# A change to a kernel

A Trainium2 kernel in raw Bass. Each change is traced through the code before it is run; then its result is given, and at the end why.

## The inputs

From the reference program:

~~~python
kernel_name = 'mk_macaron_d1_jaxref_r4_1d248c'
_drawn_inputs = setup_inputs
def setup_inputs(seed: int=0):
    np.random.seed(seed)
    _w = jnp.asarray
    def _L0_attn_setup():
        import jax, jax.numpy as jnp
        import numpy as np
        import math
        B, S, D = (4, 512, 256)
        H = 16
        HD = D // H
        DL = 64
        LAMBDA_DECAY = 0.01
        key = jax.random.key(seed)
        ks = jax.random.split(key, 8)
        sc = lambda fan_in: 1.0 / math.sqrt(fan_in)
        return {'x': jax.random.normal(ks[0], (B, S, D), dtype=jnp.float32), 'W_q': jax.random.normal(ks[1], (D, D), dtype=jnp.float32) * sc(D), 'W_k': jax.random.normal(ks[2], (D, D), dtype=jnp.float32) * sc(D), 'W_v': jax.random.normal(ks[3], (D, D), dtype=jnp.float32) * sc(D), 'W_o': jax.random.normal(ks[4], (D, D), dtype=jnp.float32) * sc(D), 'W_down_kv': jax.random.normal(ks[5], (D, DL), dtype=jnp.float32) * sc(D), 'W_up_k': jax.random.normal(ks[6], (DL, D), dtype=jnp.float32) * sc(DL), 'W_up_v': jax.random.normal(ks[7], (DL, D), dtype=jnp.float32) * sc(DL)}
    _L0_attn_in = _L0_attn_setup()
    def _L0_ffn_setup():
        import jax, jax.numpy as jnp
        import numpy as np
        EMBED = 256
        NUM_EXPERTS = 8
        TOP_K = 2
        key = jax.random.key(seed)
        ks = jax.random.split(key, 6)
        scale = EMBED ** (-0.5)
        return {'x': jax.random.normal(ks[0], (4, 1024, EMBED), jnp.float32), 'router_w': jax.random.normal(ks[1], (EMBED, NUM_EXPERTS), jnp.float32) * scale, 'router_b': jnp.zeros((NUM_EXPERTS,), jnp.float32), 'we_gate': jax.random.normal(ks[2], (NUM_EXPERTS, EMBED, EMBED), jnp.float32) * scale, 'we_up': jax.random.normal(ks[3], (NUM_EXPERTS, EMBED, EMBED), jnp.float32) * scale, 'we_down': jax.random.normal(ks[4], (NUM_EXPERTS, EMBED, EMBED), jnp.float32) * scale}
    _L0_ffn_in = _L0_ffn_setup()
    _d = {'L0_attn_x': _L0_attn_in['x'], 'L0_attn_W_q': _L0_attn_in['W_q'], 'L0_attn_W_k': _L0_attn_in['W_k'], 'L0_attn_W_v': _L0_attn_in['W_v'], 'L0_attn_W_o': _L0_attn_in['W_o'], 'L0_attn_W_down_kv': _L0_attn_in['W_down_kv'], 'L0_attn_W_up_k': _L0_attn_in['W_up_k'], 'L0_attn_W_up_v': _L0_attn_in['W_up_v'], 'L0_ffn_router_w': _L0_ffn_in['router_w'], 'L0_ffn_router_b': _L0_ffn_in['router_b'], 'L0_ffn_we_gate': _L0_ffn_in['we_gate'], 'L0_ffn_we_up': _L0_ffn_in['we_up'], 'L0_ffn_we_down': _L0_ffn_in['we_down']}
    _x0 = _d['L0_attn_x']
    _d['L0_attn_x'] = jax.random.normal(jax.random.fold_in(jax.random.key(seed), 1), (16, 1024, 256), dtype=_x0.dtype)
    del _x0
    return _d
def setup_inputs(seed=0):
    import zlib
    import numpy as np
    out = dict(_drawn_inputs(seed))
    spreads = {'L0_ffn_router_b': (0.0, 0.1)}
    factors = {}
    for name, (base, spread) in spreads.items():
        noise = np.random.default_rng([zlib.crc32(name.encode()), seed]).standard_normal(out[name].shape)
        drawn = base * np.exp(spread * noise) if base else spread * noise
        out[name] = jnp.asarray(drawn.astype(out[name].dtype))
    for name, factor in factors.items():
        out[name] = (out[name] * factor).astype(out[name].dtype)
    return out
~~~

## The kernel

This version passes the check below. Parts that the changes do not touch are left out, as marked.

~~~python
import concourse.bass as bass
from concourse import mybir
from contextlib import ExitStack
import numpy as np
F32 = mybir.dt.float32
BF16 = mybir.dt.bfloat16
F32R = mybir.dt.float32r
I32 = mybir.dt.int32
U32 = mybir.dt.uint32
ACT = mybir.ActivationFunctionType
ALU = mybir.AluOpType
AX = mybir.AxisListType
D = 256
S = 1024
H = 16
HD = 16
DL = 64
E = 8
B = 16
# ... lines 20 to 27 left out
        self.engine, self.met = engine, {}
    def wait_ge(self, sem, n):
        if n > self.met.get(id(sem), 0):
            self.met[id(sem)] = n
            self.engine.wait_ge(sem, n)
class Signal:
    def __init__(self, sem, base):
        self.sem, self.base = sem, base
    def at(self, n):
        return self.sem, (self.base + n if n > 0 else 0)
class Signals:
    def __init__(self, nc, ctx):
        self.nc, self.ctx, self.sems, self.value = nc, ctx, {}, {}
    def new(self, name, total):
        if name not in self.sems:
            self.sems[name] = self.ctx.enter_context(self.nc.semaphore(name))
            self.value[name] = 0
        s = Signal(self.sems[name], self.value[name])
        self.value[name] += total
        return s
    def ring(self, name, totals):
        return [self.new(f"{name}{i}", n) for i, n in enumerate(totals)]
# ... lines 50 to 53 left out
        self.sem, self.n = sem, 0
    def end(self, instruction):
        instruction.then_inc(self.sem, 1)
        self.n += 1
        return self.sem, self.n
def fence(w, ends):
    for sem, n in ends:
# ... lines 61 to 71 left out
            def sb(name, shape):
                return hold.enter_context(nc.sbuf_tensor("rt_" + name, shape, F32))
            self.P, self.EX, self.M = sb("P", [128, NT, 2]), sb("EX", [128, NT, 2]), sb("M", [128, NT, 2])
            self.first, self.fin = sb("first", [128, self.NR]), sb("fin", [128, self.NR])
class Moe:
    XB, Z, NX, NYB, CBF = 8, 4, 8, 6, 3
    def __init__(self, nc, sig, NT, xin, out, xs, ys, cst, w, begin, tag, tables=None, routes=None):
        self.nc, self.NT, self.NG, self.xs, self.ys = nc, NT, NT // 4, xs, ys
        self.cst, self.wt, self.tables, self.routed = cst, w, tables, routes is not None
# ... lines 81 to 90 left out
        def sb(name, shape, dt=F32):
            return ctx.enter_context(nc.sbuf_tensor(tag + name, shape, dt))
# ... lines 93 to 95 left out
        self.ident = sb("ident", [128, 128])
# ... lines 97 to 126 left out
        self.loaded = sig.new("m_loaded", 16 * (3 if self.routed else 8))
# ... lines 128 to 190 left out
    def sync(self, e, w):
# ... lines 192 to 196 left out
        if not self.routed:
            self.load_consts(e)
            for dst, src in ((self.trif[:], self.cst["tri"]), (self.rw[:], self.wt["rw"].rearrange("(k p) n -> p k n", p=128)),
                             (self.rb[:], self.wt["rb"].rearrange("(o n) -> o n", o=1).to_broadcast([128, E]))):
                e.dma_start(dst, src).then_inc(self.loaded.sem, 16)
# ... lines 202 to 231 left out
        def combine(j):
            for kind, g, _half in self.events.get(j, ()):
                z = g % self.CBF
                if kind == "store":
                    w.wait_ge(*self.added.at(g + 1))
                    e.dma_start(self.ov[g], self.Xc[:, z]).then_inc(self.o_out[z].sem, 16)
                if kind == "fetch":
                    fence(w, self.begin_rows)
                    w.wait_ge(*self.o_out[z].at(16 * (g // self.CBF)))
# ... lines 241 to 245 left out
        for j in range(NB + 2):
# ... lines 247 to 249 left out
            if j == 12 and self.tables:
                w.wait_ge(*self.rows.at(1))
                e.dma_start(self.tables[0], self.yi[:]).then_inc(self.loaded.sem, 16)
                w.wait_ge(*self.gates.at(1))
                e.dma_start(self.tables[1], self.G[:]).then_inc(self.loaded.sem, 16)
# ... lines 255 to 259 left out
    def load_consts(self, e):
        for dst, src in ((self.ident[:], self.cst["ident"]), (self.misc[:], self.cst["misc"]),
                         (self.jf[:], self.cst["jf"].to_broadcast([self.NR, NBLK]))):
            e.dma_start(dst, src).then_inc(self.loaded.sem, 16)
# ... lines 264 to 272 left out
    def tensor(self, e, w, bank):
        NG, NB, Z = self.NG, self.NB, self.Z
        fence(w, self.begin)
        w.wait_ge(*self.loaded.at(48 if self.routed else 96))
# ... lines 277 to 352 left out
    def scalar(self, e, w, bank):
        NG, NB, Z = self.NG, self.NB, self.Z
        fence(w, self.begin)
        for g in range(0 if self.routed else NG + 4):
            if 0 <= (i := g - 2) < NG:
                for k in range(2):
                    w.wait_ge(*self.x_turned.at(2 * i + k + 1))
                    w.wait_ge(*self.logits.at(i - Z + 1))
                    e.activation(self.xT[:, i % Z, k, :], bank[2 * (i % 2) + k], ACT.Copy).then_inc(self.xT_full.sem, 1)
# ... lines 362 to 366 left out
        def split_x(j):
            w.wait_ge(*self.xg_turned.at(j + 1))
            w.wait_ge(*self.gu_done.at(j - 2))
            e.activation(self.xgT[:, j % 3, 0], bank[j % 2][:, 0:256], ACT.Copy).then_inc(self.xg_hi.sem, 1)
# ... lines 371 to 374 left out
        for j in range(NB + 2):
# ... lines 376 to 379 left out
            if 1 <= j < NB + 1:
# ... lines 381 to 383 left out
                e.activation(self.hT[:, i % 2, 0], bank[4 + i % 2][:, 0:256], ACT.Copy).then_inc(self.h_hi.sem, 1)
# ... lines 385 to 389 left out
            if j >= 2:
# ... lines 391 to 393 left out
                e.activation(self.yb[:, i % self.NYB], bank[6 + i % 2][:, 0:D], ACT.Copy).then_inc(self.y_copied.sem, 1)
    def weight_hi(self, e, w, i):
        w.wait_ge(*self.w_in[i % 4].at(16 * (i // 4 + 1)))
        e.activation(self.shares[i][1][0], self.wst[:, i % 4], ACT.Copy).then_inc(self.w_hi.sem, 1)
    def vector(self, e, w, bank, own):
# ... lines 399 to 402 left out
        w.wait_ge(*self.loaded.at(48 if self.routed else 96))
# ... lines 404 to 411 left out
        for g in range(0 if self.routed else NG + 4):
# ... lines 413 to 435 left out
            if 0 <= (i := g - 3) < NG:
                z = i % Z
                w.wait_ge(*self.logits.at(i + 1))
                e.tensor_tensor(self.lg[:, z], bank[4 + i % 2][:, 0:32].rearrange("p (t e) -> p t e", t=4),
                                self.rb[:].rearrange("p (o e) -> p o e", o=1).to_broadcast([128, 4, E]), ALU.add).then_inc(self.lg_taken.sem, 1)
# ... lines 441 to 474 left out
            if g < NG:
                z, xb = g % Z, g % self.XB
                w.wait_ge(*self.x_in[xb].at(16 * (g // self.XB + 1)))
# ... lines 478 to 537 left out
        for j in range(NB + 2):
            if j < NB:
                w.wait_ge(*self.silu.at(j + 1))
                w.wait_ge(*self.h_turned.at(j - 1))
                e.tensor_tensor(self.hb[:, j % 2], self.sg[:, j % 2], bank[2 + j % 2][:, 256:512], ALU.mult).then_inc(self.h_done.sem, 1)
# ... lines 543 to 551 left out
            if j >= 2:
                i = j - 2
                w.wait_ge(*self.y_copied.at(i + 1))
                e.tensor_tensor(self.yb[:, i % self.NYB], bank[6 + i % 2][:, D:2 * D], self.yb[:, i % self.NYB], ALU.add).then_inc(self.y_taken.sem, 1)
# ... lines 556 to 566 left out
    def weights_of(self, e, w, own):
# ... lines 568 to 574 left out
        e.tensor_tensor(G[:, :, 1], G[:, :, 1], G[:, :, 0], ALU.mult).then_inc(self.gates.sem, 1)
# ... lines 576 to 626 left out
class Attention:
    NS, NP, LEAD, DIAG = 3, 4, 4, 7
    ORDER = (0, 1, 2, 3, 7, 4, 5, 6)
    def __init__(self, nc, sig, x0, ys, tables, x1, x2, parts, mdram, xs, routes, cst, w, begin):
        self.xs, self.routes = xs, routes
# ... lines 632 to 637 stand in the diff
            return ctx.enter_context(nc.sbuf_tensor("at_" + name, shape, dt))
        self.qst, self.kst = sb("qst", [99, 2 * NS, 2, S], BF16), sb("kst", [99, 2 * NS, 2, S], BF16)
        self.P, self.Sd = sb("P", [128, NP, S]), sb("Sd", [128, 4, 8, 128])
        self.V = sb("V", [128, 2, 8, H, 17])
# ... lines 642 to 650 stand in the diff
        self.wq, self.wk, self.wo = sb("wq", [128, 2, D]), sb("wk", [128, 2, D]), sb("wo", [128, 2, D])
        self.wd, self.wuk, self.wuv = sb("wd", [128, 2, DL]), sb("wuk", [128, D]), sb("wuv", [128, D])
        self.wv = self.Ou[:, 0].rearrange("p (k d) -> p k d", k=2)
        self.wT = self.ob[:, 0]
        self.wkv = sb("wkv", [128, 2, DL])
# ... lines 656 to 671 left out
        self.yib, self.gab = sb("yib", [128, 8, 2], U32), sb("gab", [128, 8, 2])
        self.rows = self.xT[:].rearrange("p k (t d) -> p (k t) d", d=D)
        self.rows2 = self.P[:, 0:2].rearrange("p a (r d) -> p (a r) d", d=D)
# ... lines 675 to 681 stand in the diff
        self.m_out, self.parts_out = sig.new("a_m_out", 16 * NPAIR), sig.ring("a_parts_out", [96 * 4 * B] * 2)
        self.stacked = sig.ring("a_stacked", [144 * n for n in shares_of(NPAIR, NS)])
        self.m_rows = sig.ring("a_m_rows", [64 * n for n in shares_of(NPAIR, NS)])
        self.res_in, self.res_out = sig.ring("a_res_in", [32 * B] * 2), sig.ring("a_res_out", [32 * B] * 2)
        self.ones_set, self.v_ones, self.v_zero = (sig.new("a_" + n, 1) for n in ("ones_set", "v_ones", "v_zero"))
        self.w_ready = sig.new("a_w_ready", 2)
# ... lines 688 to 698 stand in the diff
        self.r_scattered = sig.ring("a_r_scattered", [64 * 2 * B] * 2)
    def order(self):
        NPAIR, LEAD = self.NPAIR, self.LEAD
        yield from (("weight", 0), ("weight", 1), ("weight", 2))
        yield from (i for i in self.gather_order(0) if i)
        gather, units = [(b, self.gather_order(b)) for b in range(1, B)], [(b, self.unit_order(b)) for b in range(1, B)]
        begun, late, outs, route, after, split, pads = {0}, [], [], [], [], None, []
# ... lines 706 to 723 left out
        for item in self.unit_order(0):
# ... lines 725 to 728 left out
        for s in range(-8 - LEAD, 8 * NPAIR + 2):
# ... lines 730 to 738 left out
            turn = (p, kb) if 0 <= s < 8 * NPAIR else None
# ... lines 740 to 765 left out
            for _ in range(2 if s < 48 else 1):
                if gather and gather[0][0] - 1 in begun:
                    yield from advance(gather)
                if units and s >= 64 * units[0][0] - 76 and not (gather and gather[0][0] <= units[0][0]):
                    for item in advance(units):
                        yield item
                        if item[0] == "project" and item[2] == 3:
                            begun.add(item[1])
            if 0 < s <= 8 * NPAIR:
                wp, wk = divmod(s - 1, 8)
                yield ("W", wp, wk)
# ... lines 777 to 782 stand in the diff
            item for i in range(24) for item in ((("share_in", i + 3),) if i < 21 else ()) + (("share", i), None)])
        def share():
            for item in shares:
# ... lines 786 to 793 stand in the diff
                yield from share()
        yield from (item for item in shares if item)
# ... lines 796 to 816 left out
        for ch in range(2):
# ... lines 818 to 820 left out
    def unit_order(self, b):
        yield from (("latent", b), None)
        if not b:
            for i in range(0, 8, 2):
# ... lines 825 to 828 left out
                if i == 2:
                    yield from (("values", 0, t2) for t2 in (0, 2, 1, 3))
            return
        for i in range(8):
            yield ("project", b, i)
            if i >= 4:
                yield ("values", b, self.beside(i))
            yield from (None, ("cast", b, i, 0), None, ("rest", b, i, 0))
            if i:
                yield ("send", b, i - 1)
# ... lines 839 to 858 stand in the diff
        yield from do(1, "r_stats", "r_newton", "r_center")
        yield from do(0, "r_logits")
        yield from (("out", b, 3), ("store", b, 3))
        yield from do(1, "r_turn")
        yield from do(0, "r_pick")
        yield from do(2, "r_stats", "r_newton", "r_center")
        for t2 in range(4):
# ... lines 866 to 869 left out
            if t2 < 2:
                yield from do(t2 + 2, "r_turn")
            if t2 == 0:
                yield from do(3, "r_stats", "r_newton", "r_center")
            yield from do(t2, "r_rank", "r_place")
    def route_order(self, b, t2):
        for kind, n in (("r_stats", 1), ("r_newton", 1), ("r_center", 2), ("r_turn", 3), ("r_logits", 2), ("r_pick", 2), ("r_rank", 3), ("r_place", 2)):
            yield from (*[None] * n, (kind, b, t2))
# ... lines 878 to 890 stand in the diff
                for hh in (1, 0):
                    for qh in range(2):
                        self.unit["T", p, kb, hh, qh] = len(self.unit)
# ... lines 894 to 912 left out
    def full(self, *item):
        return self.filled.at(self.unit[item] + 1)
    def result(self, *item):
        return self.taken.at(self.unit[item] + 1)
    def m_parts(self, p):
        return self.s_taken("mturn", p)
    def s_full(self, *item):
        return self.s_filled.at(self.s_unit[item] + 1)
    def s_taken(self, *item):
        return self.s_read.at(self.s_unit[item] + 1)
# ... lines 923 to 944 left out
    def sync(self, e, w):
        NS, wt, cst = self.NS, self.w, self.cst
        w.wait_ge(*self.before.loaded.at(128))
        self.load_tables(e, 0)
        fence(w, self.begin)
        def fold(a):
            return a.rearrange("(k p) n -> p k n", p=128)
        self.load_tokens(e, 0)
# ... lines 953 to 962 stand in the diff
                if b:
                    w.wait_ge(*self.full("turn", b - 1, 1, 1))
# ... lines 965 to 971 left out
            if kind == "send":
                b, i = at
                of, hf, ch = self.projection(b, i)
# ... lines 975 to 982 left out
            if kind == "stack":
# ... lines 984 to 989 left out
                src, done = self.parts[b % 2], self.stacked[s].sem
                h = 2 * (p % 8)
                qd, kd = self.qst[:, 2 * s:2 * s + 2], self.kst[:, 2 * s:2 * s + 2]
                for c, (r0, r1) in enumerate(((0, 3), (3, 5), (5, 6))):
                    for r in range(r0, r1):
# ... lines 995 to 1000 stand in the diff
                w.wait_ge(*self.m_parts(p))
                e.dma_start(self.mdram[z].rearrange("c h t q -> (h t) c q"), self.mp[:, z]).then_inc(self.m_out.sem, 16)
                w.wait_ge(*self.m_out.at(16 * (p + 1)))
                for hh in (1, 0):
                    for v in range(2):
                        e.dma_start(self.qst[96:99, 2 * s + hh, v, :], self.mdram[z, :, hh].rearrange("c t q -> c (t q)")).then_inc(self.m_rows[s].sem, 16)
            if kind == "next":
                w.wait_ge(*self.weighed.at(8 * self.NPAIR))
                w.wait_ge(*self.x1_out.at(16 * B))
# ... lines 1010 to 1018 left out
            if kind == "res":
                b, t2 = at
                w.wait_ge(*self.x1_out.at(16 * (b + 1)))
                if 4 * b + t2 >= 2:
                    w.wait_ge(*self.s_taken("out", (4 * b + t2 - 2) // 4, (t2 - 2) % 4))
                e.dma_start(self.res[:, t2 % 2].rearrange("p (t d) -> p t d", t=2),
                            self.x1[b, 256 * t2:256 * t2 + 256].rearrange("(t p) d -> p t d", p=128)).then_inc(self.res_in[t2 % 2].sem, 16)
            if kind == "store":
                b, t2 = at
                w.wait_ge(*self.s_taken("out", b, t2))
                e.dma_start(self.x2[b, 256 * t2:256 * t2 + 256].rearrange("(t p) d -> p t d", p=128),
                            self.ob[:, t2 % 2].rearrange("p (t d) -> p t d", t=2)).then_inc(self.res_out[t2 % 2].sem, 16)
    def load_tokens(self, e, b):
        e.dma_start(self.XR[:], self.x0[b].rearrange("(t p) d -> p t d", p=128)).then_inc(self.x_in.sem, 16)
    def load_tables(self, e, b):
        e.dma_start(self.yib[:], self.tables[0][:, 8 * b:8 * b + 8, :]).then_inc(self.t_in.sem, 16)
        e.dma_start(self.gab[:], self.tables[1][:, 8 * b:8 * b + 8, :]).then_inc(self.t_in.sem, 16)
    def tensor(self, e, w, ps, bank):
# ... lines 1037 to 1043 stand in the diff
            w.wait_ge(*self.stacked[n // 2 % NS].at(144 * (n // 2 // NS + 1)))
            w.wait_ge(*self.s_read.at(z - 3))
            for col, t, key, ln, side in self.score_pieces(o):
# ... lines 1047 to 1049 left out
            ins.then_inc(self.s_filled.sem, 1)
        def turned(p, kb, hh, qh):
            s, a = (2 * p + hh) % (2 * NS), self.unit["T", p, kb, hh, qh]
            w.wait_ge(*self.m_rows[p % NS].at(64 * (p // NS + 1)))
            w.wait_ge(*self.taken.at(a - 2))
# ... lines 1055 to 1057 left out
            if qh == kb // 4:
                w.wait_ge(*self.shifted.at(2 * p + 2 - hh))
                ins = e.transpose(turns[a % 3][:, 128 * (kb % 4):128 * (kb % 4) + 128], self.Sd[:, (2 * p + hh) % 4, kb, :], self.ident[:])
            ins.then_inc(self.filled.sem, 1)
        z = 0
        for item in self.plan:
            kind, *at = item
            if item in self.unit:
                a = self.unit[item]
                to = turns[a % 3]
                w.wait_ge(*self.taken.at(a - 2))
            if kind == "weight" and at[0] < 2:
# ... lines 1070 to 1072 left out
                ins.then_inc(self.filled.sem, 1)
            if kind == "weight" and at[0] == 2:
                w.wait_ge(*self.result("weight", 1))
# ... lines 1076 to 1079 left out
                ins.then_inc(self.filled.sem, 1)
            if kind == "turn":
                b, ch, k = at
# ... lines 1083 to 1085 left out
                ins.then_inc(self.filled.sem, 1)
            if kind == "latent":
                b = at[0]
                w.wait_ge(*self.result("weight", 2))
                w.wait_ge(*self.result("turn", b, 1, 1))
# ... lines 1091 to 1093 left out
                ins.then_inc(self.filled.sem, 1)
            if kind == "project":
                b, i = at
                keys, hf, ch = self.projection(b, i)
                sl = slice(512 * ch, 512 * ch + 512)
                w.wait_ge(*self.s_read.at(z - 3))
                of = bank[z % 4]
                z += 1
                if not keys:
                    w.wait_ge(*self.result("turn", b, ch, 1))
                    for k in range(2):
                        ins = e.matmul(of, self.wq[:, k, 128 * hf:128 * hf + 128], self.xT[:, k, sl], start=(k == 0), stop=(k == 1))
                else:
                    w.wait_ge(*self.result("latent", b))
                    ins = e.matmul(of, self.wuk[DL * ch:DL * ch + DL, 128 * hf:128 * hf + 128], self.lat[DL * ch:DL * ch + DL, :], start=True, stop=True)
                    if b:
                        a = self.unit["values", b, self.beside(i)]
                        w.wait_ge(*self.taken.at(a - 2))
# ... lines 1112 to 1115 left out
                        last.then_inc(self.filled.sem, 1)
                ins.then_inc(self.s_filled.sem, 1)
            if kind == "values":
                b, t2 = at
                if not b and t2 < 2:
                    w.wait_ge(*self.result("latent", b))
                    w.wait_ge(*self.taken.at(a - 1))
                    for j in range(2):
                        t = 2 * t2 + j
                        for half, to in ((0, turns[a % 3]), (1, turns[(a + 1) % 3])):
                            ins = e.matmul(to[:, 256 * j:256 * j + 256], self.lat[DL * half:DL * half + DL, 128 * t:128 * t + 128],
                                           self.wuv[DL * half:DL * half + DL, :], start=True, stop=True)
                            if j == 1:
                                ins.then_inc(self.filled.sem, 1)
            if kind == "mturn":
                p = at[0]
                w.wait_ge(*self.m_max.at(p + 1))
                w.wait_ge(*self.s_read.at(z - 3))
                e.transpose(bank[z % 4][0:16, 0:128], self.m[:, p % 2, :], self.ident[:]).then_inc(self.s_filled.sem, 1)
                z += 1
            if kind == "r_turn":
# ... lines 1137 to 1142 left out
                ins.then_inc(self.filled.sem, 1)
            if kind == "r_logits":
                w.wait_ge(*self.result("r_turn", *at))
                w.wait_ge(*self.s_read.at(z - 3))
# ... lines 1147 to 1149 left out
                ins.then_inc(self.s_filled.sem, 1)
                z += 1
            if kind == "r_rank":
                b, t2 = at
                of = bank[z % 4]
                w.wait_ge(*self.r_consts.at(1))
                w.wait_ge(*self.r_picked.at(4 * b + t2 + 1))
                w.wait_ge(*self.s_read.at(z - 3))
                e.matmul(of[:, 0:E], self.tri[:], self.O[:, 0, :], start=True, stop=True)
                e.matmul(of[:, E:2 * E], self.tri[:], self.O[:, 1, :], start=True, stop=False)
                e.matmul(of[:, E:2 * E], self.ones[:], self.O[:, 0, :], start=False, stop=True)
                for t in range(2):
# ... lines 1162 to 1189 stand in the diff
            if kind == "step":
                score, turn = at
                for hh in range(2):
                    for u in range(2):
                        if score:
                            scores(2 * score[0] + hh, score[1], u, z)
                            z += 1
                        if turn:
                            turned(*turn, 1 - hh, u)
            if kind == "W":
                p, kb = at
                b = p // 8
                w.wait_ge(*self.result("values", b, self.last_values(b)))
                w.wait_ge(*self.v_ones.at(1))
                w.wait_ge(*self.v_zero.at(1))
                w.wait_ge(*self.ou_copied.at(p))
                for hh in (1, 0):
                    for qh in range(2):
                        w.wait_ge(*self.result("T", p, kb, hh, qh))
# ... lines 1209 to 1212 left out
    def scalar(self, e, w, ps, bank):
# ... lines 1214 to 1216 left out
        for item in self.plan:
            kind, *at = item
            if item in self.unit:
                a = self.unit[item]
                of = turns[a % 3]
                w.wait_ge(*self.filled.at(a + 1))
            if kind == "weight" and at[0] < 2:
                e.activation(self.wT.rearrange("p (j i q) -> p j i q", j=2, i=2)[:, :, at[0], :],
                             of[:, 0:256].rearrange("p (j q) -> p j q", j=2), ACT.Copy).then_inc(self.taken.sem, 1)
            if kind == "weight" and at[0] == 2:
                e.activation(self.wkv[:], of[:, 0:128].rearrange("p (k n) -> p k n", k=2), ACT.Copy).then_inc(self.taken.sem, 1)
            if kind == "turn":
                b, ch, k = at
                w.wait_ge(*self.added.at(2 * b + 2))
                if b:
                    w.wait_ge(*self.turned_read(b - 1))
                    w.wait_ge(*self.full("latent", b - 1))
                e.activation(self.xT[:, k, 512 * ch:512 * ch + 512], of, ACT.Copy).then_inc(self.taken.sem, 1)
            if kind == "latent":
                b = at[0]
                if b:
                    w.wait_ge(*self.full("values", b - 1, self.last_values(b - 1)))
                    w.wait_ge(*self.s_full("project", b - 1, 7))
                e.activation(self.lat[:], of, ACT.Copy).then_inc(self.taken.sem, 1)
            if kind == "cast":
                b, i, c = at
                j = 8 * b + i
                w.wait_ge(*(self.part_lo.at(self.part_at(b, i, 0) + 1) if c else self.s_taken("project", b, i)))
                w.wait_ge(*self.parts_out[j % 2].at(96 * (j // 2)))
                e.activation(self.pt[:, j % 2, c], self.qs[:, i % 2], ACT.Copy).then_inc(self.part_hi.sem, 1)
            if kind == "values":
                b, t2 = at
                w.wait_ge(*self.full("values", b, t2 if b else 2 + t2 % 2))
                if b >= 2:
                    w.wait_ge(*self.weighed.at(64 * (b - 1)))
                e.activation(self.V[:, b % 2, 2 * t2:2 * t2 + 2, :, 0:16], of[:, 0:512].rearrange("p (t h d) -> p t h d", t=2, h=H), ACT.Copy).then_inc(self.taken.sem, 1)
            if kind == "r_turn":
                b, t2 = at
                u = 4 * b + t2
                if u:
                    w.wait_ge(*self.s_filled.at(self.s_unit["r_logits", (u - 1) // 4, (u - 1) % 4] + 1))
# ... lines 1258 to 1268 stand in the diff
                    i = self.p_slot(p, kb, hh)
                    w.wait_ge(*self.weighed.at(i // 2 - 1))
                    for qh in range(2):
                        a = self.unit["T", p, kb, hh, qh]
                        w.wait_ge(*self.filled.at(a + 1))
                        e.activation(self.P[:, i % NP, 512 * qh:512 * qh + 512], turns[a % 3], ACT.Exp).then_inc(self.taken.sem, 1)
# ... lines 1275 to 1281 stand in the diff
        fence(w, self.begin)
        e.memset(self.V[:, :, :, :, 16:17], 1.0).then_inc(self.v_ones.sem, 1)
        e.memset(bank[4], 0.0).then_inc(self.v_zero.sem, 1)
# ... lines 1285 to 1287 left out
        for kind, *at in self.plan:
            if kind == "latent" and not at[0]:
                e.memset(self.kst[96:99, :, :, :], 1.0).then_inc(self.ones_set.sem, 1)
                e.memset(self.pzero[:], 0.0).then_inc(self.pad_set.sem, 1)
# ... lines 1292 to 1298 stand in the diff
                    e.memset(self.ones[:], 1.0).then_inc(self.r_consts.sem, 1)
                    n = own.end(e.tensor_scalar_mul(first[:], self.misc[:, 0:NR], float(self.routes.CAP)))
# ... lines 1301 to 1303 left out
                w.wait_ge(*self.x_in.at(16))
# ... lines 1305 to 1337 left out
            if kind == "step" and at[0]:
                p, o = at[0]
                for hh in range(2):
                    for u in range(2):
                        of = bank[z % 4].rearrange("p (b k) -> p b k", k=128)
                        z += 1
                        w.wait_ge(*self.s_filled.at(z))
                        if o == self.DIAG:
                            if p >= 2:
                                w.wait_ge(*self.full("T", p - 2, 7, hh, 1))
# ... lines 1348 to 1350 left out
                            ins.then_inc(self.s_read.sem, 1)
                        else:
                            w.wait_ge(*self.m_max.at(p - 1))
                            e.tensor_reduce(self.mx[:, p % 2, hh, 8 * o + 4 * u:8 * o + 4 * u + 4], of, op=ALU.max, axis=AX.X).then_inc(self.s_read.sem, 1)
            if kind == "max":
                p = at[0]
                w.wait_ge(*self.s_read.at(z))
# ... lines 1358 to 1363 left out
            if kind == "mturn":
                p = at[0]
                of, mp = bank[z % 4], self.mp[:, p % 2]
                m, rest = of[0:16, 0:128], of[0:16, 128:256]
                z += 1
                w.wait_ge(*self.s_filled.at(z))
# ... lines 1370 to 1376 left out
                e.scalar_tensor_tensor(mp[:, 2], rest, -1.0, mp[:, 1], ALU.mult, ALU.subtract).then_inc(self.s_read.sem, 1)
            if kind == "next":
                w.wait_ge(*self.weighed.at(8 * self.NPAIR))
                w.wait_ge(*self.x1_out.at(16 * B))
# ... lines 1381 to 1399 left out
            if kind == "r_stats":
                b, t2 = at
                u = 4 * b + t2
                w.wait_ge(*self.s_taken("out", b, t2))
# ... lines 1404 to 1411 left out
            if kind == "r_logits":
                b, t2 = at
                of = bank[z % 4][:, 0:2 * E].rearrange("p (t e) -> p t e", t=2)
                z += 1
                w.wait_ge(*self.s_filled.at(z))
# ... lines 1417 to 1422 left out
                e.max_index(self.i8[:, 0, :], self.m8[:, 0, :], self.lg[:, 0, :]).then_inc(self.s_read.sem, 1)
                e.max_index(self.i8[:, 1, :], self.m8[:, 1, :], self.lg[:, 1, :]).then_inc(self.r_logits.sem, 1)
            if kind == "r_rank":
                b, t2 = at
                u = 4 * b + t2
                of, rk, pr = bank[z % 4], bank[z % 4][:, 4 * E:6 * E], bank[z % 4][:, 8 * E:12 * E].rearrange("p (t k e) -> p t k e", t=2, k=2)
                z += 1
                w.wait_ge(*self.s_filled.at(z))
# ... lines 1431 to 1438 left out
                e.tensor_reduce(self.routes.P[:, 8 * b + 2 * t2:8 * b + 2 * t2 + 2, :], pr, op=ALU.add, axis=AX.X).then_inc(self.s_read.sem, 1)
# ... lines 1440 to 1446 left out
            if kind == "project":
                b, i = at
                of, ch = bank[z % 4], i % 2
                z += 1
                w.wait_ge(*self.s_filled.at(z))
                w.wait_ge(*self.part_lo.at(4 * (i // 2) if not b else max(16, 2 * (8 * b + i - 1))))
# ... lines 1453 to 1475 stand in the diff
                of = bank[z % 4]
                z += 1
                w.wait_ge(*self.s_filled.at(z))
                w.wait_ge(*self.res_in[t2 % 2].at(16 * (u // 2 + 1)))
                w.wait_ge(*self.res_out[t2 % 2].at(16 * (u // 2)))
                w.wait_ge(*self.r_normed.at(u - 1))
# ... lines 1482 to 1488 stand in the diff
        e.tensor_copy(self.routes.M[:, tt, :], self.m8[:, :, 0:2])
        k = own.end(e.tensor_copy(self.routes.EX[:, tt, :], self.i8[:, :, 0:2]))
# ... lines 1491 to 1496 left out
    def gpsimd(self, e, w, own):
# ... lines 1498 to 1500 left out
        for kind, *at in self.plan:
            if kind == "gather":
# ... lines 1503 to 1507 left out
                if b:
                    w.wait_ge(*self.turned_read(b - 1))
                    w.wait_ge(*self.full("latent", b - 1))
# ... lines 1511 to 1513 left out
            if kind == "add" and at[0]:
                b, half, k = at
                w.wait_ge(*self.x_in.at(16 * (b + 1)))
# ... lines 1517 to 1526 left out
            if kind == "newton":
# ... lines 1528 to 1538 left out
                e.tensor_tensor(rs, rs, sq, ALU.mult).then_inc(self.spread.sem, 1)
# ... lines 1540 to 1551 left out
            if kind == "r_newton":
# ... lines 1553 to 1564 left out
                e.tensor_tensor(rs, rs, sq, ALU.mult).then_inc(self.r_spread.sem, 1)
# ... lines 1566 to 1575 left out
            if kind == "r_place":
                b, t2 = at
                u = 4 * b + t2
                w.wait_ge(*self.s_taken("r_rank", b, t2))
# ... lines 1580 to 1585 left out
            if kind == "sub":
                n = at[0]
                p, hh = n // 2, n % 2
# ... lines 1589 to 1606 left out
def program(nc, a, cst, out):
    x, wq, wk, wv, wo, wdn, wuk, wuv, rw, rb, eg, eu, ed = a
    NT = B * S // 128
    with ExitStack() as ctx:
        ps = ctx.enter_context(nc.psum_tensor("psum", [128, 4096], F32))
        bank = [ps[:, 512 * i:512 * i + 512] for i in range(8)]
# ... lines 1613 to 1616 left out
        parts = nc.dram_tensor("parts", [2, 2, H, 3, HD, 2, S], BF16).ap()
# ... lines 1618 to 1623 left out
        sig = Signals(nc, ctx)
        own = Steps(ctx.enter_context(nc.semaphore("dve_steps")))
# ... lines 1626 to 1631 left out
        att.before, att.following = m1, m2
        block = ctx.enter_context(nc.Block())
        @block.sync
        def _(e):
# ... lines 1636 to 1642 left out
        def _(e):
# ... lines 1644 to 1648 left out
        def _(e):
# ... lines 1650 to 1654 left out
        def _(e):
# ... lines 1656 to 1660 left out
        def _(e):
# ... lines 1662 to 1665 left out
def kernel(**inputs):
# ... lines 1667 to 1675 left out
    for name, v in consts().items():
        arrays[f"const_{name}"] = v
        cst[name] = nc.dram_tensor(f"const_{name}", v.shape, F32, kind="ExternalInput").ap()
# ... lines 1679 to 1682 left out
~~~

## The check

Each version is built for the chip and then run in the instruction-level simulator with its race detector on. The run must end, and the outputs must be finite and agree with the reference within bounds. A version can fail by a data race, a semaphore race, a deadlock, NaN or inf, wrong values, a read of memory that it has not written, or a refusal by the build. The simulator fills memory that was never written with NaN and refuses most reads of bytes that still belong to an earlier tile. The race detector takes semaphore waits and drains, with what follows from them, as order. Queue order serves between TensorE's matmuls and transposes, except in the row-tile case below; on another engine it does not order a compute instruction's write after an earlier compute instruction's read, whatever the distance. It also counts as data races, when nothing orders them, two engines on one PSUM bank and 32-partition quadrant, reads included; two matmuls from different row tiles of one tiling mode into one bank and quadrant; and two Pool instructions in which different Q7 cores both read or both write the same 16 partitions, the cores being counted from each operand's start partition. A wait on an engine's compute instruction covers its earlier compute instructions. Most reads of SBUF or PSUM bytes last written under another tensor's name are refused, padding included.

## Change 1, to the kernel above

~~~diff
--- before.py
+++ after.py
@@ -632,6 +632,7 @@
         self.nc, self.x0, self.ys, self.tables, self.x1, self.x2 = nc, x0, ys, tables, x1, x2
         self.parts, self.mdram, self.cst, self.w, self.begin = parts, mdram, cst, w, begin
         self.NPAIR = NPAIR = B * H // 2
+        self.oval, self.oden = nc.dram_tensor("oval", [2, HD, H, S], F32).ap(), nc.dram_tensor("oden", [2, H, S], F32).ap()
         NS, NP = self.NS, self.NP
         ctx = ExitStack()
         def sb(name, shape, dt=F32):
@@ -642,9 +643,8 @@
         self.XR, self.xT, self.lat = sb("XR", [128, 8, D]), sb("xT", [128, 2, S]), sb("lat", [128, 512])
         self.qs = sb("qs", [128, 2, 2, 512])
         self.pt = sb("pt", [128, 2, 3, 2, 512], BF16)
-        self.OT, self.OF = sb("OT", [128, 2, 8, D]), sb("OF", [128, 2, 512])
+        self.OF, self.DN, _ = sb("OF", [128, 2, 2, 512]), sb("DN", [128, 2, 512]), sb("spare", [128, 2064])
         self.Ou = sb("Ou", [128, 2, 512])
-        self.rc = sb("rc", [128, 4, 4])
         self.res, self.ob = sb("res", [128, 2, 512]), sb("ob", [128, 2, 512])
         self.ident, self.Dm = sb("ident", [128, 128]), sb("Dm", [128, 128])
         self.decay = sb("decay", [128, 2, S])
@@ -675,7 +675,7 @@
         ctx.close()
         self.plan = list(self.order())
         self.number()
-        self.loaded, self.x_in = sig.new("a_loaded", 16 * 17), sig.new("a_x_in", 16 * B)
+        self.loaded, self.x_in = sig.new("a_loaded", 16 * 16), sig.new("a_x_in", 16 * B)
         self.y_in, self.x1_out = sig.new("a_y_in", 256 * B - 128), sig.new("a_x1_out", 16 * B)
         self.y_first, self.t_in = sig.new("a_y_first", 128), sig.new("a_t_in", 32 * B)
         self.pad_set, self.pad_rows = sig.new("a_pad_set", 1), sig.new("a_pad_rows", self.routes.NH - 1)
@@ -688,11 +688,13 @@
         self.added, self.var, self.normed = (sig.new("a_" + n, B * k) for n, k in (("added", 2), ("var", 1), ("normed", 1)))
         self.part_hi, self.part_lo = (sig.new("a_" + n, 16 * B) for n in ("part_hi", "part_lo"))
         self.filled, self.taken = sig.new("a_filled", len(self.unit)), sig.new("a_taken", len(self.unit))
-        self.s_filled, self.s_read = sig.new("a_s_filled", 34 * NPAIR + 20 * B), sig.new("a_s_read", 34 * NPAIR + 20 * B)
+        self.s_filled, self.s_read = sig.new("a_s_filled", 33 * NPAIR + 20 * B), sig.new("a_s_read", 33 * NPAIR + 20 * B)
         self.shifted = sig.new("a_shifted", 2 * NPAIR)
         self.m_max = sig.new("a_m_max", NPAIR)
         self.weighed, self.ou_copied = sig.new("a_weighed", 8 * NPAIR), sig.new("a_ou_copied", NPAIR)
         self.spread = sig.new("a_spread", B)
+        self.wo_in, self.o_scaled = sig.new("a_wo_in", 256), sig.new("a_o_scaled", 2 * B)
+        self.o_out, self.o_in = sig.ring("a_o_out", [80 * 4 * B] * 2), sig.ring("a_o_in", [160 * B] * 2)
         self.r_consts = sig.new("a_r_consts", 1)
         self.r_var, self.r_normed, self.r_logits, self.r_picked = (sig.new("a_r_" + n, 4 * B) for n in ("var", "normed", "logits", "picked"))
         self.r_spread = sig.new("a_r_spread", 4 * B)
@@ -777,6 +779,8 @@
                 if wk == 7:
                     late.append((wp, self.norm_order(wp)))
         yield from (("pad", r) for r in pads)
+        for _p, items in late:
+            yield from (item for item in items if item)
         yield ("next",)
         yield from (("share_in", 0), ("share_in", 1), ("share_in", 2))
         shares = iter([
@@ -786,8 +790,6 @@
                 if item is None:
                     return
                 yield item
-        for _p, items in late:
-            yield from (item for item in items if item)
         for n, item in enumerate(self.last_order()):
             yield item
             if n >= 5:
@@ -839,20 +841,22 @@
             yield from (None, None, ("cast", b, i, 1), None, ("rest", b, i, 1), None)
         yield from (None, None, ("send", b, 7), None, None)
     def norm_order(self, p):
-        yield from (None, ("norm", p))
+        yield from (None, ("osend", p))
     def out_order(self, b):
         for t2 in range(4):
             yield ("res", b, t2)
+            if t2 == 0:
+                yield from (None, ("oload", b, 0), None, ("oload", b, 1), None, None)
             if t2 % 2 == 0:
-                yield from (None, ("oturn", b, t2 // 2, 0), ("oturn", b, t2 // 2, 1), None)
+                yield from (("oscale", b, t2 // 2), None)
             yield from (None, ("out", b, t2), None, ("store", b, t2), None, None, None, None)
     def last_order(self):
         b = B - 1
         def do(t2, *kinds):
             return ((kind, b, t2) for kind in kinds)
-        yield from (("res", b, 0), ("res", b, 1), ("oturn", b, 0, 0), ("oturn", b, 0, 1), ("out", b, 0), ("store", b, 0), ("res", b, 2), ("out", b, 1), ("store", b, 1))
+        yield from (("res", b, 0), ("res", b, 1), ("oload", b, 0), ("oload", b, 1), ("oscale", b, 0), ("out", b, 0), ("store", b, 0), ("res", b, 2), ("out", b, 1), ("store", b, 1))
         yield from do(0, "r_stats", "r_newton")
-        yield from (("res", b, 3), ("oturn", b, 1, 0), ("oturn", b, 1, 1))
+        yield from (("res", b, 3), ("oscale", b, 1))
         yield from do(0, "r_center")
         yield from (("out", b, 2), ("store", b, 2))
         yield from do(0, "r_turn")
@@ -878,13 +882,13 @@
     def number(self):
         self.unit, self.s_unit, z = {}, {}, 0
         for item in self.plan:
-            if item[0] in ("project", "mturn", "norm", "out", "r_logits", "r_rank"):
+            if item[0] in ("project", "mturn", "out", "r_logits", "r_rank"):
                 self.s_unit[item] = z
                 z += 1
             if item[0] == "step" and item[1]:
                 z += 4
                 self.s_unit["scores", *item[1]] = z - 1
-            if item[0] in ("weight", "turn", "latent", "values", "oturn", "r_turn"):
+            if item[0] in ("weight", "turn", "latent", "values", "r_turn"):
                 self.unit[item] = len(self.unit)
             if item[0] == "step" and item[2]:
                 p, kb = item[2]
@@ -953,10 +957,12 @@
         for dst, src in ((self.ident[:], cst["ident"]), (self.decay[:, 0], cst["decn"]), (self.decay[:, 1], cst["decp"]),
                          (self.Dm[:], cst["dm"]), (self.wq[:], fold(wt["q"])), (self.wk[:], fold(wt["k"])),
                          (self.wv, fold(wt["v"])), (self.wd[:], fold(wt["down"])), (self.wuk[0:DL], wt["upk"]), (self.wuk[DL:128], wt["upk"]),
-                         (self.wuv[0:DL], wt["upv"]), (self.wuv[DL:128], wt["upv"]), (self.wo[:], fold(wt["o"])),
+                         (self.wuv[0:DL], wt["upv"]), (self.wuv[DL:128], wt["upv"]),
                          (self.trif[:], cst["tri"]), (self.misc[:], cst["misc"]), (self.rw[:], fold(wt["rw"])),
                          (self.rb[:], wt["rb"].rearrange("(o n) -> o n", o=1).to_broadcast([128, E]))):
             e.dma_start(dst, src).then_inc(self.loaded.sem, 16)
+        for x in range(HD):
+            e.dma_start(self.wo[16 * (x % 8):16 * (x % 8) + 16, x // 8, :], wt["o"].rearrange("(h x) n -> x h n", x=HD)[x]).then_inc(self.wo_in.sem, 16)
         for kind, *at in self.plan:
             if kind == "load":
                 b = at[0]
@@ -995,6 +1001,29 @@
                         e.dma_start(qd[16 * r:16 * r + 16], src[0, h:h + 2, c].rearrange("h d v t -> d h v t")).then_inc(done, 16)
                 for r0, n in ((0, 3), (48, 2), (80, 1)):
                     e.dma_start(kd[r0:r0 + 16 * n], src[1, h:h + 2, 0:n].rearrange("h c d v t -> (c d) h v t")).then_inc(done, 16)
+            if kind == "osend":
+                p = at[0]
+                b, h, done = p // 8, 2 * (p % 8), self.o_out[p % 2].sem
+                w.wait_ge(*self.ou_copied.at(p + 1))
+                if b >= 2 and p % 8 == 0:
+                    for ch in range(2):
+                        w.wait_ge(*self.o_in[ch].at(160 * (b - 1)))
+                for hh in (1, 0):
+                    for qh in range(2):
+                        c = 32 * (2 * hh + qh)
+                        e.dma_start(self.oval[b % 2, :, h + hh, 512 * qh:512 * qh + 512], self.Ou[c:c + 16, p % 2, :]).then_inc(done, 16)
+                e.dma_start(self.oden[b % 2, h:h + 2].rearrange("h (q t) -> (h q) t", q=2), self.Ou[16:128:32, p % 2, :]).then_inc(done, 16)
+            if kind == "oload":
+                b, ch = at
+                done, sl = self.o_in[ch].sem, slice(512 * ch, 512 * ch + 512)
+                for i in range(2):
+                    w.wait_ge(*self.o_out[i].at(320 * (b + 1)))
+                if b:
+                    w.wait_ge(*self.s_full("out", b - 1, 2 * ch + 1))
+                for x in range(8):
+                    e.dma_start(self.DN[16 * x:16 * x + 16, ch, :], self.oden[b % 2, :, sl]).then_inc(done, 16)
+                for k in range(2):
+                    e.dma_start(self.OF[:, ch, k, :], self.oval[b % 2, 8 * k:8 * k + 8, :, sl].rearrange("x h t -> (x h) t")).then_inc(done, 16)
             if kind == "msend":
                 p = at[0]
                 s, z = p % NS, p % 2
@@ -1037,7 +1066,7 @@
         NS, NP, V = self.NS, self.NP, bank[4]
         turns = bank[5:8]
         fence(w, self.begin)
-        w.wait_ge(*self.loaded.at(272))
+        w.wait_ge(*self.loaded.at(256))
         w.wait_ge(*self.w_ready.at(2))
         def scores(n, o, u, z):
             s = n % (2 * NS)
@@ -1162,28 +1191,15 @@
                     ins = e.matmul(of[:, 2 * E:3 * E], self.ones[:], self.O[:, t, :], start=(t == 0), stop=(t == 1))
                 ins.then_inc(self.s_filled.sem, 1)
                 z += 1
-            if kind == "norm":
-                p = at[0]
-                w.wait_ge(*self.ou_copied.at(p + 1))
-                w.wait_ge(*self.s_read.at(z - 3))
-                for t in range(4):
-                    ins = e.transpose(bank[z % 4][:, 128 * t:128 * t + 128], self.Ou[:, p % 2, 128 * t:128 * t + 128], self.ident[:])
-                ins.then_inc(self.s_filled.sem, 1)
-                z += 1
-            if kind == "oturn":
-                b, ch, k = at
-                w.wait_ge(*self.s_taken("norm", 8 * b + 7))
-                for t in range(4):
-                    ins = e.transpose(to[:, 128 * t:128 * t + 128], self.OT[:, b % 2, 4 * ch + t, 128 * k:128 * k + 128], self.ident[:])
-                ins.then_inc(self.filled.sem, 1)
             if kind == "out":
                 b, t2 = at
-                w.wait_ge(*self.result("oturn", b, t2 // 2, 1))
+                w.wait_ge(*self.wo_in.at(256))
+                w.wait_ge(*self.o_scaled.at(2 * b + t2 // 2 + 1))
                 w.wait_ge(*self.s_read.at(z - 3))
                 for j in range(2):
                     t = 2 * (t2 % 2) + j
                     for k in range(2):
-                        ins = e.matmul(bank[z % 4][:, D * j:D * j + D], self.OF[:, k, 128 * t:128 * t + 128], self.wo[:, k, :],
+                        ins = e.matmul(bank[z % 4][:, D * j:D * j + D], self.OF[:, t2 // 2, k, 128 * t:128 * t + 128], self.wo[:, k, :],
                                        start=(k == 0), stop=(k == 1))
                 ins.then_inc(self.s_filled.sem, 1)
                 z += 1
@@ -1258,11 +1274,6 @@
                 e.activation(self.rxT[:].rearrange("p k t -> p (k t)"), of[:, 0:512], ACT.Copy).then_inc(self.taken.sem, 1)
             if kind == "share":
                 self.following.weight_hi(e, w, at[0])
-            if kind == "oturn":
-                b, ch, k = at
-                if ch or b:
-                    w.wait_ge(*self.s_full("out", b if ch else b - 1, 1 if ch else 3))
-                e.activation(self.OF[:, k], of, ACT.Copy).then_inc(self.taken.sem, 1)
             if kind == "step" and at[1]:
                 p, kb = at[1]
                 for hh in (1, 0):
@@ -1275,7 +1286,7 @@
             if kind == "W" and at[1] == 7:
                 p = at[0]
                 w.wait_ge(*self.weighed.at(8 * p + 8))
-                w.wait_ge(*(self.s_full("norm", p - 2) if p >= 2 else self.result("weight", 2)))
+                w.wait_ge(*(self.o_out[p % 2].at(80 * (p // 2)) if p >= 2 else self.result("weight", 2)))
                 e.activation(self.Ou[:, p % 2], bank[4], ACT.Copy).then_inc(self.ou_copied.sem, 1)
     def vector(self, e, w, ps, bank, own):
         XR, ve, mv = self.XR, self.ve, self.mv
@@ -1292,7 +1303,7 @@
             if kind == "add" and not at[0]:
                 _b, half, k = at
                 if half and not k:
-                    w.wait_ge(*self.loaded.at(272))
+                    w.wait_ge(*self.loaded.at(256))
                     e.tensor_tensor(self.wk[:], self.wk[:], self.wv, ALU.add).then_inc(self.w_ready.sem, 1)
                     e.tensor_scalar_mul(self.wq[:], self.wq[:], 1.0 / 16.0).then_inc(self.w_ready.sem, 1)
                     e.tensor_copy(self.tri[:], self.trif[:])
@@ -1453,23 +1464,14 @@
                 for v in range(2):
                     ins = e.tensor_tensor(self.qs[:, i % 2, v], of, self.decay[:, v, 512 * ch:512 * ch + 512], ALU.mult)
                 ins.then_inc(self.s_read.sem, 1)
-            if kind == "norm":
-                p = at[0]
-                b, h = p // 8, 32 * (p % 8)
-                of = bank[z % 4]
-                on = of.rearrange("p (t h q x) -> p t h q x", t=4, h=2, q=2)
-                z += 1
-                w.wait_ge(*self.s_filled.at(z))
-                if b >= 2:
-                    w.wait_ge(*self.full("oturn", b - 2, 1, 1))
-                if p:
-                    w.wait_ge(*self.s_taken("norm", p - 1))
-                k = own.end(e.reciprocal(self.rc[:], of.rearrange("p (t c x) -> p t c x", t=4, c=4)[:, :, :, 16]))
-                w.wait_ge(*k)
-                for qh in range(2):
-                    ins = e.tensor_tensor(self.OT[:, b % 2, 4 * qh:4 * qh + 4, h:h + 32].rearrange("p t (h x) -> p t h x", h=2), on[:, :, :, qh, 0:16],
-                                          self.rc[:].rearrange("p t (h q) -> p t h q", q=2)[:, :, :, qh:qh + 1].to_broadcast([128, 4, 2, 16]), ALU.mult)
-                ins.then_inc(self.s_read.sem, 1)
+            if kind == "oscale":
+                b, ch = at
+                w.wait_ge(*self.o_in[ch].at(160 * (b + 1)))
+                k = own.end(e.reciprocal(self.DN[:, ch], self.DN[:, ch]))
+                w.wait_ge(*k)
+                for k in range(2):
+                    ins = e.tensor_tensor(self.OF[:, ch, k], self.OF[:, ch, k], self.DN[:, ch], ALU.mult)
+                ins.then_inc(self.o_scaled.sem, 1)
             if kind == "out":
                 b, t2 = at
                 u = 4 * b + t2
@@ -1482,7 +1484,7 @@
                 e.tensor_tensor(self.ob[:, t2 % 2], of, self.res[:, t2 % 2], ALU.add).then_inc(self.s_read.sem, 1)
     def pick(self, e, w, own, b, t2):
         u, tt = 4 * b + t2, slice(8 * b + 2 * t2, 8 * b + 2 * t2 + 2)
-        w.wait_ge(*self.loaded.at(272))
+        w.wait_ge(*self.loaded.at(256))
         w.wait_ge(*self.r_logits.at(u + 1))
         if u:
             w.wait_ge(*self.s_taken("r_rank", (u - 1) // 4, (u - 1) % 4))
~~~

### Trace

1. The diff, hunk by hunk.
 - `__init__` adds DRAM `oval` [2,16,16,1024] and `oden` [2,16,1024].
 - SBUF: `OT`, the old `OF` and `rc` go. A new `OF` [128,2,2,512], `DN` [128,2,512] and an unused `spare` arrive.
 - Semaphores: `loaded` falls to 16 x 16. `s_filled`/`s_read` fall to 33 per pair. `wo_in`, `o_scaled`, `o_out[2]`, `o_in[2]` are new.
 - Plan: `norm` becomes `osend`, `oturn` becomes `oload`/`oscale`, and the `late` flush moves before `next`.
 - `number` drops `norm` and `oturn`.
 - Sync: `wo` is loaded by 16 DMAs; `osend` and `oload` are new.
 - Tensor: both transposes go; `out` reads `OF[:, t2 // 2, k]`.
 - Scalar: the `oturn` copy goes; the `Ou` reuse wait becomes `o_out`.
 - Vector: `norm` is replaced by `oscale`; the three `loaded` waits, in tensor, `add` and `pick`, become 256.

2. SBUF layout. Old floats per partition: OT 4096 + OF 1024 + rc 16 = 5136. New: OF 2048 + DN 1024 + spare 2064 = 5136. The total is equal. `Ou` starts 64 bytes later and ends where `rc` ended, and `res` stays put. Can the following MoE's early weights now hit live bytes? They are staged after `next`, when the old code still used OT, OF, rc and Ou. The new live buffers lie inside exactly that range, so no newly live byte is exposed.

3. `loaded`. The list now holds ident, two decays, Dm, wq, wk, wv, wd (8), wuk twice, wuv twice (4), and trif, misc, rw, rb (4). That is 16 DMAs, or 256. Printed waits in tensor, `add` and `pick` all say 256. The head of `gpsimd` (1498 to 1500) is left out, so nothing is claimed about a wait there. `wo_in` gets 16 x 16 = 256, and `out` waits for `self.wo_in.at(256)` before reading `wo`.

4. Score counters. Each pair has 32 score units plus `mturn`, giving 33. Each batch has 8 project + 4 out + 4 r_logits + 4 r_rank = 20. `norm` loses its `z += 1` in tensor and vector and its entry in `number`, so all three counts agree. `oscale` touches neither z nor `s_read`. `unit` loses `oturn` in the numbering, the tensor producer and the scalar consumer. Rotation `a % 3` with `taken.at(a - 2)` stays consistent.

5. Feature order. The old norm used columns 32*(2hh+qh), values at 0:16 and the denominator at 16. Before the transpose those are partitions of `Ou`. `osend` uses `c = 32 * (2 * hh + qh)` and sends c..c+15 to `oval[b % 2, :, h + hh, 512 * qh:...]`, shape [16,512] on both sides. `Ou[16:128:32]` names partitions 16, 48, 80, 112, which are (hh,qh) = 00, 01, 10, 11. The destination "(h q) t" has 4 rows of 512 in that order. Is a partition step of 32 legal? The SBUF page of the Trainium skill demands a one-row step of compute engines; for DMA the DMA page restricts non-leading dims, and this step is in dim 0. There are no later partition steps.

6. Loading back. `OF[:, ch, k]` receives x = 8k..8k+7 and all h, so partition 16*(x%8)+h. "(x h)" merges because the x stride is 16 rows of S. `DN[16x:16x+16]` receives `oden` by h, which matches on every partition. `wo` puts row h*16+x at partition 16*(x%8)+h, slot x//8. The old OT column was head*16+x, the same row of W_o. The contraction is therefore the same sum in another order. The column slice `128 * t` with t = 2*(t2%2)+j inside half ch = t2//2 gives tokens 256*t2+128*j, the rows that `store` writes.

7. `o_out` values. Each pair gives 5 DMAs, 80. Ring p%2 gets 4 pairs per batch, 320, and 64 in all, 5120 = 80*4*16. `oload(0)` waits 320, `oload(7)` 2560, `oload(15)` 5120, on both rings. Could pair 8(b+1)'s increments fill in for an unfinished pair 8b+6? The DMA page warns about sharing a semaphore in flight. Pair 8b+8 is sent only after `ou_copied.at(8b+9)`, and scalar made that copy after `self.o_out[p % 2].at(80 * (p // 2))` = 320(b+1). Only one pair per ring is ever in flight. That same wait protects `Ou` reuse: p=2 waits 80, p=127 waits 80*63 = 5040, the sum of all earlier sends on ring 1. p = 0 and 1 keep the old `weight` wait.

8. DRAM reuse. `oval[b % 2]` is rewritten from p = 8b. Is `oload(b-2)` finished? For b=2, sync waits 160*1 on both `o_in`; for b=15, 160*14 = 2240, loads 0 to 13. The other seven pairs follow in the same queue after that blocking wait. Reads after writes are covered by step 7's full counts.

9. `o_in`, `DN`, `OF`. A load is 8 + 2 DMAs, 160; total 2560 per ring. `oscale(b,ch)` waits `160 * (b + 1)` exactly. `oload(b,ch)` with b > 0 first waits `s_full("out", b - 1, 2 * ch + 1)`: out 1 for half 0, out 3 for half 1, each the last reader of its half. That matmul waited for `o_scaled.at(2b' + ch + 1)`, so vector's use of `DN` is over too, and previous `o_in` increments are complete. Neither a data race nor a mixed count arises.

10. `oscale`. The reciprocal is in place on `DN[:, ch]`, then `own.end` and `w.wait_ge(*k)`, as the Vector page requires for a same-engine read-after-write. Rebinding `k` in the loop comes after its use. The two multiplies write disjoint slots, and the increment on the second covers the first. `o_scaled` runs 2b+1, 2b+2 up to 32, matching its total. All operands are SBUF fp32 at partition 0.

11. Denominators and first reads. Row 16 of each 32-row group is the ones column of `V`, and `bank[4]` was cleared for rows 17 to 31, as before. `OF` and `DN` are fully written under their own names before `oscale`: 8 x 16 partitions for DN and 128 for each OF slot. `spare` is never read.

12. Deadlock. Sync now blocks on `ou_copied(p+1)`. `osend(p)` comes after `("W", p, 7)` because `late.append` follows that yield. `oload` stands where the first `oturn` stood, which already needed `norm(8b+7)`; `osend` stands where `norm` stood. `osend(p-2)` before `W(p,7)` was already required by `s_full("norm", p - 2)`, and `oload(b-2)` before `osend(8b)` by the former `full("oturn", b - 2, 1, 1)`. For the last batch, the `late` flush puts `osend(127)` before `next` and `last_order`. In `last_order`, `res(15,1)` precedes `oload` but waits only for `out(14,3)`, and `res(15,2)` follows `out(15,0)`. No printed wait points forward. The lines that pace `late` and `outs` are left out but unchanged, and slot positions in both generators match.

13. `out` on PSUM. Bank `z % 4` still waits `s_read.at(z - 3)`; removing transposes removes accesses only. Six more semaphores are added; the total cannot be formed from the printed lines. Their values, at most 5120, are below the existing `parts_out` total of 96*64 = 6144.

14. Weighing. Nothing printed fails. The riskiest new access is the DRAM round trip: `oload` reads what ten kinds of transfers wrote. It is closed by `w.wait_ge(*self.o_out[i].at(320 * (b + 1)))` together with scalar's per-pair `o_out` wait. Residual risk lies in unseen lines that might use an old count, and in the stepped partition slice. The forecast is a pass.

Verdict before the run: it passes the check (chance of passing: 86 in 100).

### Result

The version passed the check. It also gave the right result on a Trainium2 chip.

## Why change 1 passed

A near version failed with a data race:

~~~text
RaceCondition: Single-core race (core 0)
WRITE(m2hT) without proper synchronization with prior op READ(at_decay) that updates a_r_scattered0 to 2016, but this WRITE only waited on a_r_scattered0 >= 1920. The prior op is SDMA packets on SWDGE queue 0 (qPoolDynamic) engines 0,1,2,3,4,5,6,7,8,9,10,11,12,13,14,15 (#761 on engine 0).
Prior Instruction I-125031 :  PL DMACopy out=[dt.float32@xs_set:[[256, 249856], [1, 256]]] in=[dt.float32@at_decay_set:[[2048, 128], [1, 256]], dt.uint32@at_idx_set+9:[[16, 128], [1, 1]], R[Pool_last_index_125029]] queue=qPoolDynamic mode=Copy oob_is_err=True cce_op=AluOpType.bypass single_packet=False ant_dge_precooked=False  update:S[a_r_scattered0]+=16
[cut]
~~~

From that version to this one:

~~~diff
--- before.py
+++ after.py
@@ -644,5 +644,5 @@
         self.qs = sb("qs", [128, 2, 2, 512])
         self.pt = sb("pt", [128, 2, 3, 2, 512], BF16)
-        self.OF, self.DN = sb("OF", [128, 2, 2, 512]), sb("DN", [128, 2, 512])
+        self.OF, self.DN, _ = sb("OF", [128, 2, 2, 512]), sb("DN", [128, 2, 512]), sb("spare", [128, 2064])
         self.Ou = sb("Ou", [128, 2, 512])
         self.res, self.ob = sb("res", [128, 2, 512]), sb("ob", [128, 2, 512])
~~~

The easiest place to break was the SBUF layout. The change drops `OT`, the old `OF` and `rc`: 4096 + 1024 + 16 = 5136 floats per partition. It adds `OF` 2048 and `DN` 1024. `sb("spare", [128, 2064])` brings the sum back to 5136, so `res`, `ob`, `ident`, `Dm`, `decay` and everything declared after them keep their addresses. `Ou` alone moves, by 16 floats, within the old range.

The near version lacks only that spare, so those tensors lie 2064 floats, 8256 bytes, lower. Its message names the pair: a Pool DMA that reads `at_decay` and writes `xs_set`, raising `a_r_scattered0` to 2016, against a write of `m2hT` that had waited only for 1920. `decay` is still the source of the routing scatter near the end, while the following MoE already uses its own buffers. Its waits fit the old overlap of the two layouts. The lowered `decay` evidently came under `m2hT`, whose writer has no wait for the last scatters. The MoE layout lines are left out: the message shows that the two tensors overlap, but which bytes they share cannot be computed here.

The rule, from the message, is that bytes shared under two names need the write to be ordered after the earlier reads, here by a wait that covers the last scatters. The new DRAM round trip is closed separately by `self.o_out[i].at(320 * (b + 1))`.

The trace in hindsight. Step 2 decided it: 5136 floats before and after, with `res` kept in place. The result supports that. The ground for its words "no newly live byte is exposed" does not hold over time: for b = 15 the old code used `OT[:, 1]`, floats 2048 to 4095 of the range, while the new `OF` keeps floats 0 to 2047 live through `last_order`, where the old `OT[:, 0]` was no longer used. Equal totals do not settle that; the pass does.
Step 12 is false twice. "slot positions in both generators match": in `out_order`, `None` items between `res` and `out` go from 3 to 6 at `t2` 0, and from 3 to 2 at `t2` 2. "waits only for `out(14,3)`": `res` also waits `x1_out.at(16 * (b + 1))`, here 256.
Step 14 is false: "ten kinds of transfers wrote". Five DMAs per pair write; ten per `oload` read.
Steps 2, 3, 12 and 13 touch left-out lines (MoE layout, `gpsimd` head, pacing, semaphore total); the pass settles those doubts for build and simulator.

To carry over. When a change shrinks or removes SBUF tensors in a phase whose addresses a later phase reuses, compare the addresses of every tensor declared after them, and check that each later write over moved bytes is ordered after their earlier readers, DMA sources included.
